# A change to a kernel

A Trainium2 kernel in raw Bass. Each change is traced through the code before it is run; then its result is given, and at the end why.

## The inputs

From the reference program:

~~~python
kernel_name = 'mk_vit_tower_d1_tok_img768_r4_45f281'
~~~

The reference program's inputs, by name, type and shape:

~~~text
x: float32 [32, 3, 64, 64]
L0_tok_W: float32 [192, 768]
L0_tok_b: float32 [192]
L0_attn_W_in: float32 [192, 768]
L0_attn_b_in: float32 [768]
L0_attn_conv_w: float32 [384, 1, 4]
L0_attn_conv_b: float32 [384]
L0_attn_W_x: float32 [384, 32]
L0_attn_b_x: float32 [32]
L0_attn_W_dt: float32 [384, 384]
L0_attn_b_dt: float32 [384]
L0_attn_W_out: float32 [384, 192]
L0_attn_b_out: float32 [192]
L0_ffn_ln1_w: float32 [192]
L0_ffn_ln1_b: float32 [192]
L0_ffn_ln2_w: float32 [192]
L0_ffn_ln2_b: float32 [192]
L0_ffn_attn_qkv_w: float32 [192, 576]
L0_ffn_attn_qkv_b: float32 [576]
L0_ffn_attn_proj_w: float32 [192, 192]
L0_ffn_attn_proj_b: float32 [192]
L0_ffn_w_g: float32 [192, 8]
L0_ffn_exp_fc_w: float32 [8, 192, 768]
L0_ffn_exp_fc_b: float32 [8, 1, 768]
L0_ffn_exp_proj_w: float32 [8, 768, 192]
L0_ffn_exp_proj_b: float32 [8, 1, 192]
~~~

## The kernel

This version passes the check below. Parts that the changes do not touch are left out, as marked.

~~~python
from contextlib import ExitStack
import numpy as np
import concourse.bass as bass
from concourse import mybir
from concourse.alu_op_type import AluOpType as ALU
F32 = mybir.dt.float32
BF16 = mybir.dt.bfloat16
I32 = mybir.dt.int32
ACT = mybir.ActivationFunctionType
AX_X = mybir.AxisListType.X
P = 128
B, T = 32, 16
N = B * T
NT = N // P
BT = P // T
D = 192
HALF = D // 2
PIX = 768
KP = PIX // P
PIECES = 6
INNER = 384
KI = INNER // P
S = 8
SS = S * S
TAPS = 4
HEADS, DH = 12, 16
HH = HEADS // 2
PAIR = 2 * DH
PAIRS = HALF // PAIR
E, TOPK = 8, 2
CAP = 160
CAP += CAP % 2
assert CAP == int(TOPK * 1.25 * N / E)
M2 = CAP // 2
QUAD = 4
REST = CAP - P
assert REST * QUAD == P
HB = 5
F = 768
KF = F // P
J = TOPK * NT
EPS = 1e-5
NEG = -1.0e30
ZERO = 256
WIN = INNER + S
PP_BIN, PP_CW, PP_CB, PP_FCB = 0, KI, KI + KI * TAPS, 2 * KI + KI * TAPS
PP_W = PP_FCB + E * KF
QP_L1W, QP_L1B, QP_L2W, QP_L2B, QP_QB, QP_KB, QP_W = 0, 2, 4, 6, 8, 10, 12
SP_DT, SP_C, SP_Z, SP_W = 0, 1, 2, 3
C_ID, C_TRI, C_ONE = 0, P, 2 * P
C_CM = 3 * P
C_TOKEN = C_CM + T
C_SLOT = C_TOKEN + NT * E * 3
C_BF = C_SLOT + CAP
C_HM = C_BF
C_BM = C_HM + 2
C_CHOICE = C_BM + 2
C_SEL = C_CHOICE + J * E
C_HALF = C_SEL + P
C_HOLE = C_HALF + 2 * NT
C_NHOLE = C_HOLE + E + E // QUAD
C_W = C_NHOLE + E + E // QUAD
PARTS = 3
NOWHERE = 1000.0
OUTPUTS = []
for e in range(E):
    OUTPUTS.append((e, e))
    if e % QUAD == QUAD - 1:
        OUTPUTS.append((e - QUAD + 1, e))
WARM = (6, 24, 4, 8, 6, 20, 4, 12, 6)
def constants():
    c = np.zeros((P, C_W), np.float32)
    p = np.arange(P)
    c[:, C_ID:C_ID + P] = np.eye(P)
    c[:, C_TRI:C_TRI + P] = p[:, None] < p[None, :]
    c[:, C_ONE:C_ONE + P] = 1.0
    c[:HALF, C_CM:C_CM + T] = np.where(np.arange(T)[None, :] <= (p[:HALF] % T)[:, None], 0.0, NEG)
    c[:, C_BM:C_BM + 2] = p[:, None] // T % 2 == np.arange(2)[None, :]
    c[:, C_HM:C_HM + 2] = c[:, C_BM:C_BM + 2] * DH ** -0.5
    token = c[:, C_TOKEN:C_TOKEN + NT * E * 3].reshape(P, NT, E, 3)
    token[..., 0] = p[:, None, None]
    token[..., 1] = 1.0
    token[..., 2] = np.arange(NT)[None, :, None] * P
    c[:, C_TOKEN:C_TOKEN + NT * E * 3] = token.reshape(P, -1)
    c[:, C_SLOT:C_SLOT + CAP] = np.arange(CAP)
    c[:, C_CHOICE:C_CHOICE + J * E] = np.tile(np.arange(E), J)
    hole = J * P + np.arange(len(OUTPUTS))[None, :] * P + p[:, None]
    c[:, C_HOLE:C_HOLE + len(OUTPUTS)] = hole
    c[:, C_NHOLE:C_NHOLE + len(OUTPUTS)] = -hole
    c[:S, C_SEL + SS:C_SEL + 2 * SS] = np.arange(SS)[None, :] // S == np.arange(S)[:, None]
    c[:, C_HALF:C_HALF + 2 * NT] = -0.5
    return c
def vit_block(nc, patches, tok_w, w_in, w_z, w_state, w_out, qkv_w, proj_w, gate_w, fc_w, pj_w,
              pp, qp, sp_par, rows, pj_b, consts, out):
    ctx = ExitStack()
    with ctx:
        def sb(name, shape, dt=F32):
            return ctx.enter_context(nc.sbuf_tensor(name, shape, dt))
        def sem(name):
            return ctx.enter_context(nc.semaphore(name))
        choice_out = nc.dram_tensor("choice_out", (J * P + len(OUTPUTS) * P, D), F32).ap()
        bank = [ctx.enter_context(nc.psum_tensor(f"bank{i}", [P, 512], F32)) for i in range(8)]
        cst = sb("cst", [P, C_W])
        cstb = sb("cstb", [P, C_BF], BF16)
        ppt = sb("ppt", [P, PP_W])
        qpt = sb("qpt", [HALF, QP_W])
        spt = sb("spt", [P, SP_W])
        row = sb("row", [P, 4, D])
        pjb = sb("pjb", [P, E + E // QUAD, D])
        pat = sb("pat", [P, KP, N])
        tokw = sb("tokw", [P, KP, D])
# ... lines 112 to 116 left out
        projw = sb("projw", [HALF, 2, D])
# ... lines 118 to 124 left out
        xp = sb("xp", [P, NT, D])
        x1 = sb("x1", [P, NT, D])
# ... lines 127 to 130 left out
        xT = sb("xT", [HALF, 2, N])
        conv = sb("conv", [P, 2, KI, N])
        xc = sb("xc", [P, KI, N])
# ... lines 134 to 140 left out
        qbm = sb("qbm", [HALF, 2])
        kT = sb("kT", [HALF, 2, N])
        hid = sb("hid", [P, HB, KF, CAP])
        flat_hid = hid[:, :, :, :].rearrange("p b f s -> p (b f s)")
        qx = flat_hid[0:HALF, 0:4 * N].rearrange("p (c b a q) -> p c b a q", c=2, b=B, a=2)
        px = flat_hid[:, 4 * N:4 * N + NT * HEADS * 2 * T].rearrange("p (t h a q) -> p t h a q", t=NT, h=HEADS, a=2)
        v = sb("v", [P, NT, HEADS, DH + 1])
        nmax = sb("nmax", [HALF, 2, B])
        prob = xc[0:HALF, 0:2, :]
        den = sb("den", [P, NT, HEADS])
        o = tokw[:, 0:NT, :]
        oT = kT
        top = sb("top", [P, NT, 8])
        chosen = sb("chosen", [P, NT, 8], mybir.dt.uint32)
        hotb = sb("hotb", [P, J, E], BF16)
        gap = sb("gap", [P, NT])
        wgt = sb("wgt", [P, J])
        pos = sb("pos", [P, J, E])
# ... lines 159 to 174 left out
        ident = cst[:, C_ID:C_ID + P]
        hmask = cst[0:HALF, C_HM:C_HM + 2]
        bmask = cst[:, C_BM:C_BM + 2]
        in_tok = [sem(f"in_tok{i}") for i in range(PIECES)]
        in_cst, in_small, in_ssm, in_rows, in_attn, in_zero = (sem(n) for n in (
            "in_cst", "in_small", "in_ssm", "in_rows", "in_attn", "in_zero"))
        in_fc = [sem(f"in_fc{e}") for e in range(E)]
        in_pj = [sem(f"in_pj{e}") for e in range(E)]
        in_pjb = sem("in_pjb")
        zeros_ready, zero_rows = sem("zeros_ready"), sem("zero_rows")
        cstb_ready = sem("cstb_ready")
        tok_acc, ln_T, xz_acc, st_acc, ssm_acc, qk_acc, v_acc, s_acc, p_T, o_acc, o_T, x1_acc = (sem(n) for n in (
            "tok_acc", "ln_T", "xz_acc", "st_acc", "ssm_acc", "qk_acc", "v_acc", "s_acc", "p_T", "o_acc", "o_T",
            "x1_acc"))
        lg_acc, pos_acc, xb_acc, fc_acc, pj_acc = (sem(n) for n in ("lg_acc", "pos_acc", "xb_acc", "fc_acc", "pj_acc"))
        ln_ready, xT_act, xT_dve, conv_in, conv_out, xc_ready, small_ready = (sem(n) for n in (
            "ln_ready", "xT_act", "xT_dve", "conv_in", "conv_out", "xc_ready", "small_ready"))
        sz_ready, xrep_ready, decay_ready, g_ready, hb_ready, h_ready = (sem(n) for n in (
            "sz_ready", "xrep_ready", "decay_ready", "g_ready", "hb_ready", "h_ready"))
        qx_act, qx_dve, kT_ready, v_ready, shifted, prob_ready, px_ready, o_ready, oT_act, oT_dve = (
            sem(n) for n in ("qx_act", "qx_dve", "kT_ready", "v_ready", "shifted", "prob_ready", "px_ready",
                             "o_ready", "oT_act", "oT_dve"))
        xpb_ready, h2_ready, base_ready, gap_ready, wgt_ready, hotb_ready, put_ready, oh_ready = (sem(n) for n in (
            "xpb_ready", "h2_ready", "base_ready", "gap_ready", "wgt_ready", "hotb_ready", "put_ready",
            "oh_ready"))
        part_act, part_pool, bcw_ready, token_ready = (sem(n) for n in ("part_act", "part_pool", "bcw_ready", "token_ready"))
        scattered, xbT_ready, hid_ready, y_ready, res_ready, stored = (
            sem(n) for n in ("scattered", "xbT_ready", "hid_ready", "y_ready", "res_ready", "stored"))
        gathered = [sem(f"gathered{t}") for t in range(NT)]
        dve_step, pool_step = sem("dve_step"), sem("pool_step")
        ln_pool, x1_ready, put_sum = sem("ln_pool"), sem("x1_ready"), sem("put_sum")
        ones_ready, var_ready, rstd_ready = sem("ones_ready"), sem("var_ready"), sem("rstd_ready")
        block = ctx.enter_context(nc.Block())
        @block.sync
        def _(sync):
            for i in range(PIECES):
                k = slice(i * KP // PIECES, (i + 1) * KP // PIECES)
                sync.dma_start(pat[:, k, :], patches[:, k, :]).then_inc(in_tok[i], 16)
            sync.dma_start(win[:], w_in).then_inc(in_ssm, 16)
            sync.dma_start(winz[:], w_z).then_inc(in_ssm, 16)
            sync.dma_start(wst[:], w_state).then_inc(in_ssm, 16)
            sync.dma_start(wout[:], w_out).then_inc(in_ssm, 16)
            sync.dma_start(qkvw[:], qkv_w).then_inc(in_attn, 16)
            sync.dma_start(projw[:], proj_w).then_inc(in_attn, 16)
            sync.dma_start(gatew[:], gate_w).then_inc(in_attn, 16)
            sync.wait_ge(zeros_ready, 1)
            sync.dma_start(choice_out[0:J * P, :].rearrange("(p n) d -> p (n d)", p=P).rearrange(
                "p (r z) -> p r z", z=ZERO), zeros[:].unsqueeze(1).to_broadcast([P, J * D // ZERO, ZERO])).then_inc(
                    zero_rows, 16)
            for e in range(E):
                sync.dma_start(fcw[:, e, :, :], fc_w[:, e, :, :]).then_inc(in_fc[e], 16)
                sync.dma_start(pjw[:, e, :, :], pj_w[:, e, :, :]).then_inc(in_pj[e], 16)
            sync.wait_ge(scattered, 16 * len(OUTPUTS))
            for t in range(NT):
                sync.dma_start(got[:, t:J:NT, :], choice_out[0:J * P, :].rearrange("(j p) d -> p j d", p=P)[
                    :, t:J:NT, :]).then_inc(gathered[t], 16)
            for t in range(NT):
                sync.wait_ge(res_ready, t + 1)
                sync.dma_start(out[t * P:(t + 1) * P, :], h2[:, t, :]).then_inc(stored, 16)
            sync.wait_ge(stored, 16 * NT)
        @block.gpsimd
        def _(pool):
            steps = [0]
            def step(ins):
                steps[0] += 1
                ins.then_inc(pool_step, 1)
                pool.wait_ge(pool_step, steps[0])
            nc.gpsimd.memset(zeros[:], 0.0).then_inc(zeros_ready, 1)
            nc.gpsimd.memset(v[:, :, :, DH:DH + 1], 1.0).then_inc(ones_ready, 1)
            def rstd_of(n, width):
                pool.wait_ge(var_ready, n)
                nc.gpsimd.tensor_tensor(rstd[:, 0:width], ve[:, 0:width], cst[:, C_HALF:C_HALF + width],
                                        ALU.pow).then_inc(rstd_ready, 1)
            def rows_of_last_tile(src, to, factor):
                nc.gpsimd.tensor_scalar(to[:, NT - 1, :], src[:, NT - 1, :], mv[:, NT - 1, 0:1],
                                        rstd[:, factor * NT + NT - 1:factor * NT + NT], ALU.subtract,
                                        ALU.mult).then_inc(ln_pool, 1)
            pool.wait_ge(in_cst, 16)
            rstd_of(1, NT)
            pool.wait_ge(rstd_ready, 1)
            rows_of_last_tile(h, xh, 0)
            pool.wait_ge(in_rows, 16)
            pool.wait_ge(ln_ready, NT - 1)
            pool.wait_ge(ln_pool, 1)
            nc.gpsimd.tensor_tensor(h[:], h[:], row[:, 1:2, :].to_broadcast([P, NT, D]), ALU.add).then_inc(hb_ready, 1)
            rstd_of(2, 2 * NT)
            pool.wait_ge(rstd_ready, 2)
            rows_of_last_tile(h2, xh, 0)
            for t in range(NT):
                ins = nc.gpsimd.tensor_scalar(xp[:, t, :], h2[:, t, :], mv[:, t, 0:1], rstd[:, NT + t:NT + t + 1],
                                              ALU.subtract, ALU.mult)
            step(ins)
            nc.gpsimd.tensor_tensor(xp[:], xp[:], row[:, 3:4, :].to_broadcast([P, NT, D]), ALU.add).then_inc(xpb_ready, 1)
            rstd_of(3, NT)
            pool.wait_ge(rstd_ready, 3)
            rows_of_last_tile(x1, xh, 0)
            pool.wait_ge(part_act, 1)
            nc.gpsimd.tensor_tensor(left, xh[:], parts[:, 0, :, :], ALU.subtract).then_inc(part_pool, 1)
            pool.wait_ge(part_act, 2)
            pool.wait_ge(part_pool, 1)
            nc.gpsimd.tensor_tensor(parts[:, 2, :, :], left, parts[:, 1, :, :], ALU.subtract).then_inc(part_pool, 1)
            nc.gpsimd.tensor_tensor(h2[:], h2[:], x1[:], ALU.add).then_inc(base_ready, 1)
            pool.wait_ge(zero_rows, 16)
            for n in range(len(OUTPUTS)):
                pool.wait_ge(put_ready, n + 1)
                pool.wait_ge(y_ready, n + 1)
                nc.gpsimd.indirect_dma_start(
                    out=choice_out, out_offset=bass.IndirectOffsetOnAxis(ap=put[:, n:n + 1], axis=0),
                    in_=y_rows[:, n, :], in_offset=None).then_inc(scattered, 16)
        @block.scalar
        def _(act):
# ... lines 286 to 289 left out
            act.dma_start(ppt[:], pp).then_inc(in_small, 16)
            act.dma_start(qpt[:], qp).then_inc(in_small, 16)
            act.dma_start(spt[:], sp_par).then_inc(in_small, 16)
            act.dma_start(row[:], rows.partition_broadcast(P)).then_inc(in_rows, 16)
            act.dma_start(pjb[:, 0:E, :], pj_b.partition_broadcast(P)).then_inc(in_pjb, 16)
            for e in range(E):
# ... lines 296 to 298 left out
            act.wait_ge(in_cst, 16)
            nc.scalar.activation(cstb[:], cst[:, 0:C_BF], ACT.Copy).then_inc(cstb_ready, 1)
            act.wait_ge(ln_T, 1)
            nc.scalar.activation(xT[:, 0, :], bank[4][0:HALF, :], ACT.Copy).then_inc(xT_act, 1)
            act.wait_ge(bcw_ready, 1)
            for m in range(KI):
                act.wait_ge(xz_acc, m + 1)
                nc.scalar.activation(conv[:, 0, m, :], bank[(6 + m) % 8][:], ACT.Identity,
                                     bias=ppt[:, PP_BIN + m:PP_BIN + m + 1]).then_inc(conv_in, 1)
                own = PP_CW + m * TAPS + TAPS - 1
                nc.scalar.activation(conv[:, 1, m, :], bank[(6 + m) % 8][:], ACT.Identity, scale=ppt[:, own:own + 1],
                                     bias=bcw[:, m:m + 1]).then_inc(conv_in, 1)
            act.wait_ge(xz_acc, KI + 1)
            nc.scalar.activation(sz[:], bank[1][0:SS, :], ACT.Silu, bias=spt[0:SS, SP_Z:SP_Z + 1]).then_inc(sz_ready, 1)
            for m in range(KI):
                act.wait_ge(conv_out, m + 1)
                nc.scalar.activation(xc[:, m, :], conv[:, 1, m, :], ACT.Silu,
                                     bias=ppt[:, PP_CB + m:PP_CB + m + 1]).then_inc(xc_ready, 1)
            act.wait_ge(st_acc, 1)
            nc.scalar.activation(xrep[SS:2 * SS, :], bank[4][SS:2 * SS, :], ACT.Copy).then_inc(xrep_ready, 1)
            act.wait_ge(st_acc, 2)
            act.wait_ge(small_ready, 2)
            nc.scalar.activation(decay[:], bank[2][0:SS, :], ACT.Sigmoid, scale=-1.0, bias=ndtb[:]).then_inc(decay_ready, 1)
            act.wait_ge(ln_T, 3)
            nc.scalar.activation(xT[:, 0, :], bank[1][0:HALF, :], ACT.Identity, scale=qpt[:, QP_L1W:QP_L1W + 1],
                                 bias=qpt[:, QP_L1B:QP_L1B + 1]).then_inc(xT_act, 1)
            act.wait_ge(qk_acc, 1)
            act.wait_ge(small_ready, 2)
            for a in range(2):
                nc.scalar.activation(qx[:, 0, :, a, :], bank[3][0:HALF, :].rearrange("p (b q) -> p b q", b=B),
                                     ACT.Identity, scale=hmask[:, a:a + 1], bias=qbm[:, a:a + 1]).then_inc(qx_act, 1)
            for c in range(2):
                act.wait_ge(qk_acc, c + 3)
                nc.scalar.activation(kT[:, c, :], bank[5 + c][0:HALF, :], ACT.Identity,
                                     bias=qpt[:, QP_KB + c:QP_KB + c + 1]).then_inc(kT_ready, 1)
            for c in range(2):
                act.wait_ge(shifted, c + 1)
                nc.scalar.activation(prob[:, c, :], prob[:, c, :], ACT.Exp).then_inc(prob_ready, 1)
            act.wait_ge(o_T, 1)
            nc.scalar.activation(oT[:, 0, :], bank[3][0:HALF, :], ACT.Copy).then_inc(oT_act, 1)
            act.wait_ge(ln_T, 5)
            nc.scalar.activation(xT[:, 0, :], bank[1][0:HALF, :], ACT.Identity, scale=qpt[:, QP_L2W:QP_L2W + 1],
                                 bias=qpt[:, QP_L2B:QP_L2B + 1]).then_inc(xT_act, 1)
            act.wait_ge(ln_ready, 3 * (NT - 1))
            act.wait_ge(ln_pool, 3)
            nc.scalar.activation(parts[:, 0, :, :], xh[:], ACT.Copy).then_inc(part_act, 1)
            act.wait_ge(part_pool, 1)
            nc.scalar.activation(parts[:, 1, :, :], left, ACT.Copy).then_inc(part_act, 1)
            act.wait_ge(gap_ready, 1)
            for k in range(TOPK):
                nc.scalar.activation(wgt[:, k * NT:(k + 1) * NT], gap[:], ACT.Sigmoid,
                                     scale=(1.0, -1.0)[k]).then_inc(wgt_ready, 1)
            for e in range(E):
                for m in range(2):
# ... lines 353 to 357 left out
                    for n in range(KF // 2):
                        f = m * KF // 2 + n
                        nc.scalar.activation(
                            hid[:, e % HB, f, :], bank[2 * (e % 2) + m][:, n * CAP:(n + 1) * CAP], ACT.Gelu,
                            bias=ppt[:, PP_FCB + e * KF + f:PP_FCB + e * KF + f + 1]).then_inc(hid_ready, 1)
        @block.tensor
        def _(pe):
            mm = nc.tensor.matmul
            def keep_warm(to, n):
                for _ in range(n):
                    mm(to[:], zeros_b[:, 0:P], zeros_b[:], start=True, stop=True)
            def transpose_halves(to, src, signal, ready):
                for c in range(2):
                    for t in range(NT):
                        if c == 0:
                            ready(t)
                        ins = nc.tensor.transpose(to[c][0:HALF, t * P:(t + 1) * P], src[:, t, c * HALF:(c + 1) * HALF],
                                                  ident)
                    ins.then_inc(signal, 1)
            def normalised(n):
                def ready(t):
                    if t < NT - 1:
                        pe.wait_ge(ln_ready, n * (NT - 1) + t + 1)
                    else:
                        pe.wait_ge(ln_pool, n + 1)
                return ready
# ... lines 384 to 403 left out
            for m in range(KI):
                for c in range(2):
                    ins = mm(bank[(6 + m) % 8][:], win[:, c, m * P:(m + 1) * P], xT[:, c, :], start=(c == 0), stop=(c == 1))
                ins.then_inc(xz_acc, 1)
            for c in range(2):
                ins = mm(bank[1][0:SS, :], winz[:, c, :], xT[:, c, :], start=(c == 0), stop=(c == 1))
            ins.then_inc(xz_acc, 1)
            keep_warm(bank[3], WARM[3])
            pe.wait_ge(xc_ready, 1)
            mm(bank[4][:], cst[0:S, C_SEL:C_SEL + P], xc[0:S, 0, :], start=True, stop=True).then_inc(st_acc, 1)
            for k in range(KI):
                pe.wait_ge(xc_ready, k + 1)
                ins = mm(bank[2][:], wst[:, k, 0:2 * SS], xc[:, k, :], start=(k == 0), stop=(k == KI - 1))
            ins.then_inc(st_acc, 1)
            for k in range(KI):
                ins = mm(bank[3][0:SS, :], wst[:, k, 2 * SS:3 * SS], xc[:, k, :], start=(k == 0), stop=(k == KI - 1))
            ins.then_inc(st_acc, 1)
            keep_warm(bank[0], WARM[4])
            pe.wait_ge(g_ready, 1)
            for t in range(NT):
                mm(bank[(5 + t) % 8][:, 0:D], cz[:, t * P:(t + 1) * P], wout[:], start=True, stop=True).then_inc(ssm_acc, 1)
            keep_warm(bank[3], WARM[5])
            transpose_halves((bank[1], bank[2]), xh, ln_T, normalised(1))
# ... lines 427 to 430 left out
            for kind in range(2):
                for c in range(2):
                    at = kind * D + c * HALF
                    for k in range(2):
                        ins = mm(bank[3 + 2 * kind + c][0:HALF, :], qkvw[:, k, at:at + HALF], xT[:, k, :],
                                 start=(k == 0), stop=(k == 1))
                    ins.then_inc(qk_acc, 1)
            for t in range(NT):
                for k in range(2):
                    ins = mm(bank[(7, 0)[t // 2]][:, (t % 2) * D:(t % 2 + 1) * D], xT[:, k, t * P:(t + 1) * P],
                             qkvw[:, k, 2 * D:3 * D], start=(k == 0), stop=(k == 1))
                ins.then_inc(v_acc, 1)
            pe.wait_ge(cstb_ready, 1)
            for c in range(2):
                mm(bank[1 + c][0:HALF, :], cstb[0:HALF, C_ID:C_ID + HALF],
                   cstb[0:HALF, C_CM:C_CM + T].unsqueeze(1).to_broadcast([HALF, B, T]), start=True, stop=False,
                   skip_group_check=True)
                pe.wait_ge((qx_act, qx_dve)[c], 2)
                pe.wait_ge(kT_ready, c + 1)
                for b in range(B):
                    for i in range(PAIRS):
                        r = slice(i * PAIR, (i + 1) * PAIR)
                        ins = mm(bank[1 + c][r, b * T:(b + 1) * T], qx[r, c, b, :, :].rearrange("p h q -> p (h q)"),
                                 kT[r, c, b * T:(b + 1) * T], start=False, stop=(b == B - 1), skip_group_check=True,
                                 tile_position=(i * PAIR, i * PAIR))
                ins.then_inc(s_acc, 1)
            for c in range(2):
                pe.wait_ge(prob_ready, c + 1)
                for t in range(NT):
                    ins = nc.tensor.transpose(bank[3 + t][:, c * HALF:(c + 1) * HALF], prob[:, c, t * P:(t + 1) * P],
                                              ident[0:HALF, 0:HALF])
                    if c == 1:
                        ins.then_inc(p_T, 1)
            pe.wait_ge(ones_ready, 1)
            pe.wait_ge(v_ready, NT)
            for t in range(NT):
                pe.wait_ge(px_ready, t + 1)
                for hd in range(HEADS):
                    for i in range(P // PAIR):
                        r = slice(i * PAIR, (i + 1) * PAIR)
                        ins = mm(bank[(7 + t) % 8][r, hd * (DH + 1):(hd + 1) * (DH + 1)],
                                 px[r, t, hd, :, :].rearrange("p b q -> p (b q)"), v[r, t, hd, :], start=True, stop=True,
                                 tile_position=(i * PAIR, i * PAIR))
                ins.then_inc(o_acc, 1)
            transpose_halves((bank[3], bank[4]), o, o_T, lambda t: pe.wait_ge(o_ready, t + 1))
            pe.wait_ge(oT_act, 1)
            pe.wait_ge(oT_dve, 1)
            for t in range(NT):
                for k in range(2):
                    ins = mm(bank[(5 + t) % 8][:, 0:D], oT[:, k, t * P:(t + 1) * P], projw[:, k, :],
                             start=(k == 0), stop=(k == 1))
                ins.then_inc(x1_acc, 1)
            keep_warm(bank[3], WARM[7])
            transpose_halves((bank[1], bank[2]), xh, ln_T, normalised(2))
            pe.wait_ge(xT_act, 3)
            pe.wait_ge(xT_dve, 3)
            for t in range(NT):
                for k in range(2):
                    for j in range(QUAD):
# ... lines 490 to 525 left out
            def hidden(e):
                pe.wait_ge(xbT_ready, 2 * (e + 1))
                pe.wait_ge(in_fc[e], 16)
                if e >= 2:
                    pe.wait_ge(hid_ready, KF * (e - 1))
                for f in range(KF):
                    to = bank[2 * (e % 2) + f // (KF // 2)][:, f % (KF // 2) * CAP:(f % (KF // 2) + 1) * CAP]
                    for c in range(2):
                        ins = mm(to, fcw[:, e, c, f * P:(f + 1) * P], xbT[:, e % 2, c, :], start=(c == 0), stop=(c == 1))
                    if f % (KF // 2) == KF // 2 - 1:
                        ins.then_inc(fc_acc, 1)
# ... lines 537 to 567 left out
        def _(dve):
            V = nc.vector
            steps, sums = [0], [0]
            def step(ins):
                steps[0] += 1
                ins.then_inc(dve_step, 1)
                dve.wait_ge(dve_step, steps[0])
            norms = [0]
            def layer_norm(src, to, both=False, added=None):
                for t in range(NT):
                    if added:
                        added(t)
                    ins = V.bn_stats(st[:, t, :], src[:, t, :])
                step(ins)
                for t in range(NT):
                    ins = V.bn_aggr(mv[:, t, :], st[:, t, :])
                step(ins)
                if both:
                    V.tensor_scalar(ve[:, 0:NT], mv[:, :, 1], 1.0 + EPS, EPS * EPS, ALU.mult, ALU.add)
                    V.tensor_scalar(ve[:, NT:2 * NT], mv[:, :, 1], EPS, None, ALU.add).then_inc(var_ready, 1)
                else:
                    V.tensor_scalar(ve[:, 0:NT], mv[:, :, 1], EPS, None, ALU.add).then_inc(var_ready, 1)
                norms[0] += 1
                dve.wait_ge(rstd_ready, norms[0])
                for t in range(NT - 1):
                    V.tensor_scalar(to[:, t, :], src[:, t, :], mv[:, t, 0:1], rstd[:, t:t + 1],
                                    ALU.subtract, ALU.mult).then_inc(ln_ready, 1)
            dve.wait_ge(in_rows, 16)
            def add_b(t):
                dve.wait_ge(tok_acc, t + 1)
                V.tensor_tensor(h[:, t, :], bank[t][:, 0:D], row[:, 0, :], ALU.add).then_inc(h_ready, 1)
                dve.wait_ge(h_ready, t + 1)
            layer_norm(h, xh, added=add_b)
            dve.wait_ge(in_small, 48)
            dve.wait_ge(in_cst, 16)
            V.tensor_scalar(ndtb[:], spt[0:SS, SP_DT:SP_DT + 1], -1.0, None, ALU.mult).then_inc(small_ready, 1)
            cw = ppt[:, PP_CW:PP_CW + KI * TAPS].rearrange("p (m s) -> p m s", m=KI)[:, :, TAPS - 1]
            V.tensor_tensor(bcw[:], ppt[:, PP_BIN:PP_BIN + KI], cw, ALU.mult).then_inc(bcw_ready, 1)
            dve.wait_ge(ln_T, 2)
            V.tensor_copy(xT[:, 1, :], bank[5][0:HALF, :]).then_inc(xT_dve, 1)
            V.tensor_scalar(qbm[:], hmask, qpt[:, QP_QB:QP_QB + 1], None, ALU.mult).then_inc(small_ready, 1)
            for m in range(KI):
                dve.wait_ge(conv_in, 2 * (m + 1))
# ... lines 611 to 619 left out
            dve.wait_ge(xrep_ready, 1)
            dve.wait_ge(st_acc, 2)
            V.scalar_tensor_tensor(bx[:], bank[2][SS:2 * SS, :], spt[SS:2 * SS, SP_DT:SP_DT + 1], xrep[SS:2 * SS, :],
                                   ALU.add, ALU.mult)
            dve.wait_ge(decay_ready, 1)
            step(V.memset(decay[:].rearrange("p (b t) -> p b t", b=B)[:, :, 0:1], 0.0))
            step(V.tensor_tensor_scan(hs, decay[:], bx[:], 0.0, ALU.mult, ALU.add))
            dve.wait_ge(st_acc, 3)
            dve.wait_ge(sz_ready, 1)
            step(V.scalar_tensor_tensor(cz[:], bank[3][0:SS, :], spt[0:SS, SP_C:SP_C + 1], sz[:], ALU.add, ALU.mult))
            V.tensor_tensor(cz[:], hs, cz[:], ALU.mult).then_inc(g_ready, 1)
            dve.wait_ge(hb_ready, 1)
            def add_ssm(t):
                dve.wait_ge(ssm_acc, t + 1)
                V.tensor_tensor(h2[:, t, :], bank[(5 + t) % 8][:, 0:D], h[:, t, :], ALU.add).then_inc(h2_ready, 1)
                dve.wait_ge(h2_ready, t + 1)
            layer_norm(h2, xh, both=True, added=add_ssm)
            dve.wait_ge(ln_T, 4)
            V.tensor_scalar(xT[:, 1, :], bank[2][0:HALF, :], qpt[:, QP_L1W + 1:QP_L1W + 2], qpt[:, QP_L1B + 1:QP_L1B + 2],
                            ALU.mult, ALU.add).then_inc(xT_dve, 1)
            dve.wait_ge(qk_acc, 2)
            for a in range(2):
                V.tensor_scalar(qx[:, 1, :, a, :], bank[4][0:HALF, :].rearrange("p (b q) -> p b q", b=B),
                                qpt[:, QP_QB + 1:QP_QB + 2], hmask[:, a:a + 1], ALU.add, ALU.mult).then_inc(qx_dve, 1)
            for t in range(NT):
                dve.wait_ge(v_acc, 2 * (t // 2) + 2)
                V.tensor_tensor(v[:, t, :, 0:DH], bank[(7, 0)[t // 2]][:, (t % 2) * D:(t % 2 + 1) * D].rearrange(
                    "p (h d) -> p h d", h=HEADS), row[:, 2, :].rearrange("p (h d) -> p h d", h=HEADS),
                    ALU.add).then_inc(v_ready, 1)
            for c in range(2):
                dve.wait_ge(s_acc, c + 1)
                scores = bank[1 + c][0:HALF, :].rearrange("p (b k) -> p b k", b=B)
                step(V.tensor_reduce(nmax[:, c, :], scores, AX_X, ALU.max))
                V.tensor_tensor(prob[:, c, :].rearrange("p (b k) -> p b k", b=B), scores,
                                nmax[:, c, :].unsqueeze(2).to_broadcast([HALF, B, T]), ALU.subtract).then_inc(shifted, 1)
            for t in range(NT):
                dve.wait_ge(p_T, t + 1)
                V.tensor_tensor(px[:, t, :, :, :],
                                bank[3 + t][:, 0:D].rearrange("p (h q) -> p h q", h=HEADS).unsqueeze(2).to_broadcast(
                                    [P, HEADS, 2, T]),
                                bmask.unsqueeze(1).unsqueeze(3).to_broadcast([P, HEADS, 2, T]),
                                ALU.mult).then_inc(px_ready, 1)
            for t in range(NT):
                dve.wait_ge(o_acc, t + 1)
                ot = bank[(7 + t) % 8][:, 0:HEADS * (DH + 1)].rearrange("p (h d) -> p h d", h=HEADS)
                step(V.reciprocal(den[:, t, :], ot[:, :, DH]))
                V.tensor_tensor(o[:, t, :].rearrange("p (h d) -> p h d", h=HEADS), ot[:, :, 0:DH],
                                den[:, t, :].unsqueeze(2).to_broadcast([P, HEADS, DH]), ALU.mult).then_inc(o_ready, 1)
            dve.wait_ge(o_T, 2)
            V.tensor_copy(oT[:, 1, :], bank[4][0:HALF, :]).then_inc(oT_dve, 1)
            dve.wait_ge(xpb_ready, 1)
            def add_attention(t):
                dve.wait_ge(x1_acc, t + 1)
                V.tensor_tensor(x1[:, t, :], bank[(5 + t) % 8][:, 0:D], xp[:, t, :], ALU.add).then_inc(x1_ready, 1)
                dve.wait_ge(x1_ready, t + 1)
            layer_norm(x1, xh, added=add_attention)
            dve.wait_ge(ln_T, 6)
            V.tensor_scalar(xT[:, 1, :], bank[2][0:HALF, :], qpt[:, QP_L2W + 1:QP_L2W + 2], qpt[:, QP_L2B + 1:QP_L2B + 2],
                            ALU.mult, ALU.add).then_inc(xT_dve, 1)
            dve.wait_ge(lg_acc, 1)
            for t in range(NT):
# ... lines 681 to 689 left out
            ins.then_inc(hotb_ready, 1)
            V.tensor_tensor(gap[:], top[:, :, 0], top[:, :, 1], ALU.subtract).then_inc(gap_ready, 1)
            dve.wait_ge(hotb_ready, 1)
            V.scalar_tensor_tensor(token[:, :, :, 2], hotb[:, NT:J, :], float(N), token[:, :, :, 2],
                                   ALU.mult, ALU.add).then_inc(token_ready, 1)
            step(V.tensor_tensor(miss[:], hotb[:, 0:NT, :], hotb[:, NT:J, :], ALU.add))
            step(V.tensor_scalar(miss[:], miss[:], -NOWHERE, NOWHERE, ALU.mult, ALU.add))
# ... lines 697 to 700 left out
            def one_hot(e):
                if e >= 2:
                    dve.wait_ge(xb_acc, e - 1)
                for t in range(NT):
                    V.tensor_scalar(oh[:, e % 2, t, :], cstb[:, C_SLOT:C_SLOT + CAP], place[:, t, e:e + 1], None,
                                    ALU.is_equal).then_inc(oh_ready, 1)
            def affine(e):
                dve.wait_ge(xb_acc, e + 1)
                if e >= 2:
                    dve.wait_ge(fc_acc, 2 * (e - 1))
                for c in range(2):
                    V.tensor_scalar(xbT[:, e % 2, c, :], bank[5 + e % 2][0:HALF, c * CAP:(c + 1) * CAP],
                                    qpt[:, QP_L2W + c:QP_L2W + c + 1], qpt[:, QP_L2B + c:QP_L2B + c + 1],
                                    ALU.mult, ALU.add).then_inc(xbT_ready, 1)
            def rows_of_slots(e):
                j = e % QUAD
# ... lines 717 to 728 left out
            def outputs(n):
                dve.wait_ge(pj_acc, n + 1)
                first_e, last_e = OUTPUTS[n]
                own = first_e if first_e == last_e else E + first_e // QUAD
                V.tensor_tensor(y_rows[:, n, :], bank[(4, 7)[n % 2]][:, 0:D], pjb[:, own, :], ALU.add).then_inc(y_ready, 1)
# ... lines 734 to 757 left out
def kernel(x, L0_tok_W, L0_tok_b, L0_attn_W_in, L0_attn_b_in, L0_attn_conv_w, L0_attn_conv_b, L0_attn_W_x,
# ... lines 759 to 764 left out
    def a(v):
        return np.asarray(v)
    def halves(w):
        return a(w).reshape(2, HALF, -1).transpose(1, 0, 2)
    def chunks(w):
        w = a(w)
        return w.reshape(w.shape[0] // P, P, -1).transpose(1, 0, 2)
    def by_j(w):
        return np.tile(w, S)
    def by_i(w):
        return np.repeat(w, S, axis=-1)
# ... lines 776 to 812 left out
    for name, v in data.items():
        v = np.ascontiguousarray(v)
        arrays[f"in_{name}"] = v
        args.append(nc.dram_tensor(f"in_{name}", v.shape, mybir.dt.from_np(v.dtype), kind="ExternalInput").ap())
    args.append(nc.dram_tensor("out_0_dram", (N, D), F32, kind="ExternalOutput").ap())
# ... lines 818 to 821 left out
~~~

## The check

Each version is built for the chip and then run in the instruction-level simulator with its race detector on. The run must end, and the outputs must be finite and agree with the reference within bounds. A version can fail by a data race, a semaphore race, a deadlock, NaN or inf, wrong values, a read of memory that it has not written, or a refusal by the build. The simulator fills memory that was never written with NaN and refuses most reads of bytes that still belong to an earlier tile.

## Change 1, to the kernel above

~~~diff
--- before.py
+++ after.py
@@ -27,6 +27,10 @@
 HH = HEADS // 2
 PAIR = 2 * DH
 PAIRS = HALF // PAIR
+U = 2
+UB, UN = B // U, N // U
+UT = NT // U
+IP = P // PAIR
 E, TOPK = 8, 2
 CAP = 160
 CAP += CAP % 2
@@ -67,7 +71,9 @@
     OUTPUTS.append((e, e))
     if e % QUAD == QUAD - 1:
         OUTPUTS.append((e - QUAD + 1, e))
-WARM = (6, 24, 4, 8, 6, 20, 4, 12, 6)
+WARM = (6, 24, 4, 8, 6, 20, 4, 12, 6, 3, 4, 4, 4, 2, 4)
+O_BANK = ((7, 0, 3, 4), (1, 2, 5, 6))
+X1_BANK = (7, 0, 3, 4)
 def constants():
     c = np.zeros((P, C_W), np.float32)
     p = np.arange(P)
@@ -144,12 +150,13 @@
         flat_hid = hid[:, :, :, :].rearrange("p b f s -> p (b f s)")
         qx = flat_hid[0:HALF, 0:4 * N].rearrange("p (c b a q) -> p c b a q", c=2, b=B, a=2)
         px = flat_hid[:, 4 * N:4 * N + NT * HEADS * 2 * T].rearrange("p (t h a q) -> p t h a q", t=NT, h=HEADS, a=2)
-        v = sb("v", [P, NT, HEADS, DH + 1])
-        nmax = sb("nmax", [HALF, 2, B])
-        prob = xc[0:HALF, 0:2, :]
-        den = sb("den", [P, NT, HEADS])
-        o = tokw[:, 0:NT, :]
-        oT = kT
+        v = sb("v", [P, NT, D])
+        top_score = sb("top_score", [HALF, 2 * UB])
+        total = sb("total", [HALF, U, 2 * UB])
+        prob = xc[0:HALF, 0:U, :]
+        o_half = tokw[0:HALF, :, :].rearrange("p k d -> p (k d)")[:, 0:2 * N].rearrange(
+            "p (u i n) -> p u i n", u=U, i=IP)
+        oT = xT[:, :, :].rearrange("p c n -> p (c n)").rearrange("p (k i n) -> p k i n", k=2 * NT, i=IP)
         top = sb("top", [P, NT, 8])
         chosen = sb("chosen", [P, NT, 8], mybir.dt.uint32)
         hotb = sb("hotb", [P, J, E], BF16)
@@ -183,17 +190,16 @@
         in_pjb = sem("in_pjb")
         zeros_ready, zero_rows = sem("zeros_ready"), sem("zero_rows")
         cstb_ready = sem("cstb_ready")
-        tok_acc, ln_T, xz_acc, st_acc, ssm_acc, qk_acc, v_acc, s_acc, p_T, o_acc, o_T, x1_acc = (sem(n) for n in (
-            "tok_acc", "ln_T", "xz_acc", "st_acc", "ssm_acc", "qk_acc", "v_acc", "s_acc", "p_T", "o_acc", "o_T",
-            "x1_acc"))
+        tok_acc, ln_T, xz_acc, st_acc, ssm_acc, qk_acc, v_acc, s_acc, p_T, o_acc, x1_acc = (sem(n) for n in (
+            "tok_acc", "ln_T", "xz_acc", "st_acc", "ssm_acc", "qk_acc", "v_acc", "s_acc", "p_T", "o_acc", "x1_acc"))
         lg_acc, pos_acc, xb_acc, fc_acc, pj_acc = (sem(n) for n in ("lg_acc", "pos_acc", "xb_acc", "fc_acc", "pj_acc"))
         ln_ready, xT_act, xT_dve, conv_in, conv_out, xc_ready, small_ready = (sem(n) for n in (
             "ln_ready", "xT_act", "xT_dve", "conv_in", "conv_out", "xc_ready", "small_ready"))
         sz_ready, xrep_ready, decay_ready, g_ready, hb_ready, h_ready = (sem(n) for n in (
             "sz_ready", "xrep_ready", "decay_ready", "g_ready", "hb_ready", "h_ready"))
-        qx_act, qx_dve, kT_ready, v_ready, shifted, prob_ready, px_ready, o_ready, oT_act, oT_dve = (
-            sem(n) for n in ("qx_act", "qx_dve", "kT_ready", "v_ready", "shifted", "prob_ready", "px_ready",
-                             "o_ready", "oT_act", "oT_dve"))
+        qx_act, qx_dve, kT_act, kT_dve, v_ready, shifted, exp_ready, prob_ready, px_act, px_dve, o_ready, oT_ready = (
+            sem(n) for n in ("qx_act", "qx_dve", "kT_act", "kT_dve", "v_ready", "shifted", "exp_ready", "prob_ready",
+                             "px_act", "px_dve", "o_ready", "oT_ready"))
         xpb_ready, h2_ready, base_ready, gap_ready, wgt_ready, hotb_ready, put_ready, oh_ready = (sem(n) for n in (
             "xpb_ready", "h2_ready", "base_ready", "gap_ready", "wgt_ready", "hotb_ready", "put_ready",
             "oh_ready"))
@@ -203,7 +209,9 @@
         gathered = [sem(f"gathered{t}") for t in range(NT)]
         dve_step, pool_step = sem("dve_step"), sem("pool_step")
         ln_pool, x1_ready, put_sum = sem("ln_pool"), sem("x1_ready"), sem("put_sum")
-        ones_ready, var_ready, rstd_ready = sem("ones_ready"), sem("var_ready"), sem("rstd_ready")
+        var_ready, rstd_ready = sem("var_ready"), sem("rstd_ready")
+        def pT(t):
+            return bank[5 + t // UT][:, t % UT * D:(t % UT + 1) * D].rearrange("p (h q) -> p h q", h=HEADS)
         block = ctx.enter_context(nc.Block())
         @block.sync
         def _(sync):
@@ -240,7 +248,6 @@
                 ins.then_inc(pool_step, 1)
                 pool.wait_ge(pool_step, steps[0])
             nc.gpsimd.memset(zeros[:], 0.0).then_inc(zeros_ready, 1)
-            nc.gpsimd.memset(v[:, :, :, DH:DH + 1], 1.0).then_inc(ones_ready, 1)
             def rstd_of(n, width):
                 pool.wait_ge(var_ready, n)
                 nc.gpsimd.tensor_tensor(rstd[:, 0:width], ve[:, 0:width], cst[:, C_HALF:C_HALF + width],
@@ -327,15 +334,28 @@
             for a in range(2):
                 nc.scalar.activation(qx[:, 0, :, a, :], bank[3][0:HALF, :].rearrange("p (b q) -> p b q", b=B),
                                      ACT.Identity, scale=hmask[:, a:a + 1], bias=qbm[:, a:a + 1]).then_inc(qx_act, 1)
-            for c in range(2):
-                act.wait_ge(qk_acc, c + 3)
-                nc.scalar.activation(kT[:, c, :], bank[5 + c][0:HALF, :], ACT.Identity,
-                                     bias=qpt[:, QP_KB + c:QP_KB + c + 1]).then_inc(kT_ready, 1)
-            for c in range(2):
-                act.wait_ge(shifted, c + 1)
-                nc.scalar.activation(prob[:, c, :], prob[:, c, :], ACT.Exp).then_inc(prob_ready, 1)
-            act.wait_ge(o_T, 1)
-            nc.scalar.activation(oT[:, 0, :], bank[3][0:HALF, :], ACT.Copy).then_inc(oT_act, 1)
+            act.wait_ge(qk_acc, 3)
+            nc.scalar.activation(kT[:, 0, :], bank[5][0:HALF, :], ACT.Identity,
+                                 bias=qpt[:, QP_KB:QP_KB + 1]).then_inc(kT_act, 1)
+            def spread_probabilities(t):
+                act.wait_ge(p_T, t + 1)
+                for a in range(2):
+                    nc.scalar.activation(px[:, t, :, a, :], pT(t), ACT.Copy, scale=bmask[:, a:a + 1]).then_inc(
+                        px_act, 1)
+            def outputs_of_even_heads(u):
+                act.wait_ge(o_acc, u + 1)
+                for i in range(IP):
+                    nc.scalar.activation(o_half[:, u, i, :], bank[O_BANK[u][i]][0:HALF, 0:P], ACT.Copy,
+                                         scale=bmask[0:HALF, 0:1]).then_inc(o_ready, 1)
+            act.wait_ge(shifted, 1)
+            nc.scalar.activation(prob[:, 0, :], prob[:, 0, :], ACT.Exp).then_inc(exp_ready, 1)
+            for t in range(NT // U):
+                spread_probabilities(t)
+            act.wait_ge(shifted, 2)
+            nc.scalar.activation(prob[:, 1, :], prob[:, 1, :], ACT.Exp).then_inc(exp_ready, 1)
+            outputs_of_even_heads(0)
+            spread_probabilities(NT - 1)
+            outputs_of_even_heads(1)
             act.wait_ge(ln_T, 5)
             nc.scalar.activation(xT[:, 0, :], bank[1][0:HALF, :], ACT.Identity, scale=qpt[:, QP_L2W:QP_L2W + 1],
                                  bias=qpt[:, QP_L2B:QP_L2B + 1]).then_inc(xT_act, 1)
@@ -435,52 +455,81 @@
                         ins = mm(bank[3 + 2 * kind + c][0:HALF, :], qkvw[:, k, at:at + HALF], xT[:, k, :],
                                  start=(k == 0), stop=(k == 1))
                     ins.then_inc(qk_acc, 1)
-            for t in range(NT):
+            def values(t):
                 for k in range(2):
                     ins = mm(bank[(7, 0)[t // 2]][:, (t % 2) * D:(t % 2 + 1) * D], xT[:, k, t * P:(t + 1) * P],
                              qkvw[:, k, 2 * D:3 * D], start=(k == 0), stop=(k == 1))
                 ins.then_inc(v_acc, 1)
             pe.wait_ge(cstb_ready, 1)
-            for c in range(2):
-                mm(bank[1 + c][0:HALF, :], cstb[0:HALF, C_ID:C_ID + HALF],
+            for u in range(U):
+                mm(bank[1 + u][0:HALF, :], cstb[0:HALF, C_ID:C_ID + HALF],
                    cstb[0:HALF, C_CM:C_CM + T].unsqueeze(1).to_broadcast([HALF, B, T]), start=True, stop=False,
                    skip_group_check=True)
-                pe.wait_ge((qx_act, qx_dve)[c], 2)
-                pe.wait_ge(kT_ready, c + 1)
-                for b in range(B):
-                    for i in range(PAIRS):
-                        r = slice(i * PAIR, (i + 1) * PAIR)
-                        ins = mm(bank[1 + c][r, b * T:(b + 1) * T], qx[r, c, b, :, :].rearrange("p h q -> p (h q)"),
-                                 kT[r, c, b * T:(b + 1) * T], start=False, stop=(b == B - 1), skip_group_check=True,
-                                 tile_position=(i * PAIR, i * PAIR))
-                ins.then_inc(s_acc, 1)
-            for c in range(2):
-                pe.wait_ge(prob_ready, c + 1)
-                for t in range(NT):
-                    ins = nc.tensor.transpose(bank[3 + t][:, c * HALF:(c + 1) * HALF], prob[:, c, t * P:(t + 1) * P],
-                                              ident[0:HALF, 0:HALF])
-                    if c == 1:
-                        ins.then_inc(p_T, 1)
-            pe.wait_ge(ones_ready, 1)
-            pe.wait_ge(v_ready, NT)
-            for t in range(NT):
-                pe.wait_ge(px_ready, t + 1)
-                for hd in range(HEADS):
-                    for i in range(P // PAIR):
-                        r = slice(i * PAIR, (i + 1) * PAIR)
-                        ins = mm(bank[(7 + t) % 8][r, hd * (DH + 1):(hd + 1) * (DH + 1)],
-                                 px[r, t, hd, :, :].rearrange("p b q -> p (b q)"), v[r, t, hd, :], start=True, stop=True,
-                                 tile_position=(i * PAIR, i * PAIR))
+            values(0)
+            for u in range(U):
+                for c in range(2):
+                    if u == 0:
+                        pe.wait_ge((qx_act, qx_dve)[c], 2)
+                        pe.wait_ge((kT_act, kT_dve)[c], 1)
+                    for n in range(UB):
+                        b = u * UB + n
+                        at = c * UN + n * T
+                        for i in range(PAIRS):
+                            r = slice(i * PAIR, (i + 1) * PAIR)
+                            ins = mm(bank[1 + u][r, at:at + T], qx[r, c, b, :, :].rearrange("p h q -> p (h q)"),
+                                     kT[r, c, b * T:(b + 1) * T], start=False, stop=(c == 1 and n == UB - 1),
+                                     skip_group_check=True, tile_position=(i * PAIR, i * PAIR))
+                        if n == UB - 1 and c == 1:
+                            ins.then_inc(s_acc, 1)
+                        if n == UB // 2 and 2 * u + c < NT - 1:
+                            values(2 * u + c + 1)
+                        if 2 * u + c == NT - 1 and n in (4, 12):
+                            keep_warm(bank[3], WARM[9])
+            def transpose_probabilities(u):
+                pe.wait_ge(prob_ready, u + 1)
+                for t in range(u * UT, (u + 1) * UT):
+                    for c in range(2):
+                        at = c * UN + t % UT * P
+                        to = t % UT * D + c * HALF
+                        ins = nc.tensor.transpose(bank[5 + u][:, to:to + HALF], prob[:, u, at:at + P],
+                                                  ident[0:HALF, 0:HALF])
+                    ins.then_inc(p_T, 1)
+            def attend(u):
+                for t in range(u * UT, (u + 1) * UT):
+                    if t == NT - 2:
+                        pe.wait_ge(px_dve, 1)
+                    else:
+                        pe.wait_ge(px_act, 2 * min(t + 1, NT - 1))
+                for t in range(u * UT, (u + 1) * UT):
+                    for pair in range(HEADS // 2):
+                        c, g = pair // PAIRS, pair % PAIRS
+                        for i in range(IP):
+                            r = slice(i * PAIR, (i + 1) * PAIR)
+                            ins = mm(bank[O_BANK[u][i]][g * PAIR:(g + 1) * PAIR, 0:2 * P].rearrange(
+                                         "p (h k n) -> p h k n", h=2, k=2 * UT)[:, :, t % UT * 2 + c, :],
+                                     v[r, t, pair * PAIR:(pair + 1) * PAIR],
+                                     px[r, t, 2 * pair:2 * pair + 2, :, :].rearrange("p h a q -> p h (a q)"),
+                                     start=True, stop=True, tile_position=(i * PAIR, g * PAIR))
                 ins.then_inc(o_acc, 1)
-            transpose_halves((bank[3], bank[4]), o, o_T, lambda t: pe.wait_ge(o_ready, t + 1))
-            pe.wait_ge(oT_act, 1)
-            pe.wait_ge(oT_dve, 1)
-            for t in range(NT):
-                for k in range(2):
-                    ins = mm(bank[(5 + t) % 8][:, 0:D], oT[:, k, t * P:(t + 1) * P], projw[:, k, :],
-                             start=(k == 0), stop=(k == 1))
-                ins.then_inc(x1_acc, 1)
-            keep_warm(bank[3], WARM[7])
+            def project_attention(u):
+                pe.wait_ge(oT_ready, IP * (u + 1))
+                for t in range(u * UT, (u + 1) * UT):
+                    for k in range(2):
+                        ins = mm(bank[X1_BANK[t]][:, 0:D], oT[:, 2 * t + k, :, :].rearrange("p i n -> p (i n)"), projw[:, k, :],
+                                 start=(k == 0), stop=(k == 1))
+                    ins.then_inc(x1_acc, 1)
+            keep_warm(bank[3], WARM[10])
+            transpose_probabilities(0)
+            pe.wait_ge(v_ready, 2)
+            keep_warm(bank[3], WARM[11])
+            attend(0)
+            keep_warm(bank[6], WARM[12])
+            transpose_probabilities(1)
+            project_attention(0)
+            pe.wait_ge(px_act, 2 * (NT - 1))
+            attend(1)
+            project_attention(1)
+            keep_warm(bank[5], WARM[7])
             transpose_halves((bank[1], bank[2]), xh, ln_T, normalised(2))
             pe.wait_ge(xT_act, 3)
             pe.wait_ge(xT_dve, 3)
@@ -641,36 +690,49 @@
             for a in range(2):
                 V.tensor_scalar(qx[:, 1, :, a, :], bank[4][0:HALF, :].rearrange("p (b q) -> p b q", b=B),
                                 qpt[:, QP_QB + 1:QP_QB + 2], hmask[:, a:a + 1], ALU.add, ALU.mult).then_inc(qx_dve, 1)
-            for t in range(NT):
-                dve.wait_ge(v_acc, 2 * (t // 2) + 2)
-                V.tensor_tensor(v[:, t, :, 0:DH], bank[(7, 0)[t // 2]][:, (t % 2) * D:(t % 2 + 1) * D].rearrange(
-                    "p (h d) -> p h d", h=HEADS), row[:, 2, :].rearrange("p (h d) -> p h d", h=HEADS),
-                    ALU.add).then_inc(v_ready, 1)
-            for c in range(2):
-                dve.wait_ge(s_acc, c + 1)
-                scores = bank[1 + c][0:HALF, :].rearrange("p (b k) -> p b k", b=B)
-                step(V.tensor_reduce(nmax[:, c, :], scores, AX_X, ALU.max))
-                V.tensor_tensor(prob[:, c, :].rearrange("p (b k) -> p b k", b=B), scores,
-                                nmax[:, c, :].unsqueeze(2).to_broadcast([HALF, B, T]), ALU.subtract).then_inc(shifted, 1)
-            for t in range(NT):
-                dve.wait_ge(p_T, t + 1)
-                V.tensor_tensor(px[:, t, :, :, :],
-                                bank[3 + t][:, 0:D].rearrange("p (h q) -> p h q", h=HEADS).unsqueeze(2).to_broadcast(
-                                    [P, HEADS, 2, T]),
-                                bmask.unsqueeze(1).unsqueeze(3).to_broadcast([P, HEADS, 2, T]),
-                                ALU.mult).then_inc(px_ready, 1)
-            for t in range(NT):
-                dve.wait_ge(o_acc, t + 1)
-                ot = bank[(7 + t) % 8][:, 0:HEADS * (DH + 1)].rearrange("p (h d) -> p h d", h=HEADS)
-                step(V.reciprocal(den[:, t, :], ot[:, :, DH]))
-                V.tensor_tensor(o[:, t, :].rearrange("p (h d) -> p h d", h=HEADS), ot[:, :, 0:DH],
-                                den[:, t, :].unsqueeze(2).to_broadcast([P, HEADS, DH]), ALU.mult).then_inc(o_ready, 1)
-            dve.wait_ge(o_T, 2)
-            V.tensor_copy(oT[:, 1, :], bank[4][0:HALF, :]).then_inc(oT_dve, 1)
+            dve.wait_ge(qk_acc, 4)
+            V.tensor_scalar(kT[:, 1, :], bank[6][0:HALF, :], qpt[:, QP_KB + 1:QP_KB + 2], None, ALU.add).then_inc(kT_dve, 1)
+            def copy_values(g):
+                dve.wait_ge(v_acc, 2 * g + 2)
+                V.tensor_tensor(v[:, 2 * g:2 * g + 2, :], bank[(7, 0)[g]][:, 0:2 * D].rearrange(
+                    "p (t d) -> p t d", t=2), row[:, 2:3, :].to_broadcast([P, 2, D]), ALU.add).then_inc(v_ready, 1)
+            def shift(u):
+                dve.wait_ge(s_acc, u + 1)
+                scores = bank[1 + u][0:HALF, :].rearrange("p (b k) -> p b k", k=T)
+                step(V.tensor_reduce(top_score[:], scores, AX_X, ALU.max))
+                V.tensor_tensor(prob[:, u, :].rearrange("p (b k) -> p b k", k=T), scores,
+                                top_score[:].unsqueeze(2).to_broadcast([HALF, 2 * UB, T]), ALU.subtract).then_inc(
+                                    shifted, 1)
+            def normalise(u):
+                dve.wait_ge(exp_ready, u + 1)
+                weights = prob[:, u, :].rearrange("p (b k) -> p b k", k=T)
+                step(V.tensor_reduce(total[:, u, :], weights, AX_X, ALU.add))
+                step(V.reciprocal(total[:, u, :], total[:, u, :]))
+                V.tensor_tensor(weights, weights, total[:, u, :].unsqueeze(2).to_broadcast([HALF, 2 * UB, T]),
+                                ALU.mult).then_inc(prob_ready, 1)
+            def outputs_of_odd_heads(u):
+                for i in range(IP):
+                    dve.wait_ge(o_ready, IP * u + i + 1)
+                    V.scalar_tensor_tensor(oT[:, u * 2 * UT:(u + 1) * 2 * UT, i, :],
+                                           bank[O_BANK[u][i]][0:HALF, P:2 * P].rearrange("p (k n) -> p k n", k=2 * UT),
+                                           bmask[0:HALF, 1:2],
+                                           o_half[:, u, i, :].rearrange("p (k n) -> p k n", k=2 * UT), ALU.mult, ALU.add).then_inc(oT_ready, 1)
+            copy_values(0)
+            shift(0)
+            normalise(0)
+            copy_values(1)
+            shift(1)
+            normalise(1)
+            outputs_of_odd_heads(0)
+            dve.wait_ge(p_T, NT - 1)
+            V.tensor_tensor(px[:, NT - 2, :, :, :],
+                            pT(NT - 2).unsqueeze(2).to_broadcast([P, HEADS, 2, T]),
+                            bmask.unsqueeze(1).unsqueeze(3).to_broadcast([P, HEADS, 2, T]), ALU.mult).then_inc(px_dve, 1)
+            outputs_of_odd_heads(1)
             dve.wait_ge(xpb_ready, 1)
             def add_attention(t):
                 dve.wait_ge(x1_acc, t + 1)
-                V.tensor_tensor(x1[:, t, :], bank[(5 + t) % 8][:, 0:D], xp[:, t, :], ALU.add).then_inc(x1_ready, 1)
+                V.tensor_tensor(x1[:, t, :], bank[X1_BANK[t]][:, 0:D], xp[:, t, :], ALU.add).then_inc(x1_ready, 1)
                 dve.wait_ge(x1_ready, t + 1)
             layer_norm(x1, xh, added=add_attention)
             dve.wait_ge(ln_T, 6)
~~~

### Trace

1. Hunks in order.
 - Constants: U=2, UB=16, UN=256, UT=2, IP=4; WARM grows to 15 entries; O_BANK and X1_BANK are new.
 - Buffers: `v` loses its ones column. `top_score` and `total` replace `nmax` and `den`. `o_half` lies over tokw and `oT` over xT.
 - Semaphores: o_T, kT_ready, px_ready, oT_act, oT_dve and ones_ready go; kT_act, kT_dve, exp_ready, px_act, px_dve and oT_ready come. `pT(t)` names bank 5+t//2.
 - Pool: the ones memset goes.
 - Act: kT half 0, px for t=0,1,3, exp, and even heads.
 - PE: values interleaved with scores, then transposes, attend and projection by halves u.
 - DVE: kT half 1, value copies, shift, normalise, odd heads, px for t=2, and x1 from X1_BANK.

2. Do removed signals leave a wait behind? `pe.wait_ge(ones_ready, 1)` goes with its memset, and the o_T, oT_act and oT_dve waits go with their increments. The kT waits become `(kT_act, kT_dve)[c], 1`, one increment each. No printed wait is orphaned.

3. Shapes of the views. tokw holds 6*192 = 1152 columns, and o_half takes 1024 as 2 x 4 x 128. xT holds 1024, which is 8 x 4 x 32 for oT. hid holds 5*6*160 = 4800, and qx plus px take 2048 + 1536 = 3584. All fit. Whether a left-out line also aliases tokw's last columns is not visible.

4. Scores. For u=0, c=0, n=0, b is 0 and columns are 0:16 of bank 1; at u=1, c=1, n=15, b is 31 and columns are 496:512 of bank 2. The mask matmul sets bits over all 512 columns of 96 partitions, and the score matmuls use start=False, so they add. values(1), (2), (3) follow n=8 of the first three passes and write banks 7, 0, 0. These are not the score banks, so no score bits are cleared. keep_warm goes to bank 3 at n=4 and 12 of the last pass, after qx_act reached 2. s_acc rises once per u, as `shift` expects.

5. DVE order against deadlock. copy_values(0) needs v_acc 2, and values(1) is issued in pass 0. shift(0) needs s_acc 1; normalise(0) needs exp_ready 1, which Act gives after shifted 1. copy_values(1) needs v_acc 4, issued in pass 2, before PE waits prob_ready 1. attend(0) needs v_ready 2 and px_act 4; Act's two spreads give 4. Exp 1 follows them and frees normalise(1). Even heads 0 need o_acc 1, odd heads 0 need o_ready 1 to 4, projection 0 needs oT_ready 4. px_dve comes after p_T 3, and attend(1) takes px_dve 1 and px_act 6. The chain ends.

6. Attend arithmetic. The output view is 2 x 4 x 32 of 256 columns; for t=0, pair 0, k=0; for t=1, pair 5, c=1, g=2 and k=3. Moving px is 32 x (2, 32) and stationary v is 32 x 32. Rows 0:16 of each block are right in the h=0 columns and rows 16:32 in the h=1 columns. Act keeps the first with bmask column 0, and DVE adds the second with column 1. oT index 2t+c then matches `oT[:, 2 * t + k, :, :]`. All 96 rows by 256 columns are written before being read. Row tile i always goes to its own bank, so different row tiles do not meet in one bank here.

7. Softmax. total is reduced, inverted and applied with `step` waits between. top_score is reused for u=1 only after normalise(0), whose exp_ready follows shifted 1. The mask is finite, so no inf arises. `bmask` scale is a [P,1] pointer, which the Trainium skill's ScalarE page allows for an ACTIVATE in general; whether the builder limits it for Copy is not stated.

8. Reuse of the output banks. Banks 7 and 0 are read by copy_values, covered by `pe.wait_ge(v_ready, 2)`. Banks 3 and 4 were read for qx, covered by the qx waits. In attend(1), banks 1 and 2 are covered by prob_ready 2, bank 5 by px_act 4, and bank 6 by px_dve 1 with px_act 6. Projection waits oT_ready, which follows both readers. xT's overwrite through oT follows o_acc, issued after values(3). Even and odd heads alternate safely: DVE enters bank i after Act's o_ready for it.

9. Is bank 5 shared at the transposes? PE, u=0: t=0 fills columns 0:192 of bank 5, then `ins.then_inc(p_T, 1)` gives 1; t=1 goes on to columns 192:384 of the same bank with no wait between. Act holds `act.wait_ge(p_T, t + 1)`, so for t=0 it starts at p_T=1 and reads all 128 partitions of bank 5. Nothing holds PE's two t=1 transposes until that read ends, and nothing holds Act until p_T=2. The columns are disjoint, but the PSUM page of the Trainium skill says a TensorE write and a ScalarE read in one bank and quadrant collide whether or not their columns overlap. Act has just issued exp 0 and has no other work there, so it is ready.

10. The same for bank 6, u=1. DVE's `dve.wait_ge(p_T, NT - 1)` passes at 3 and reads bank 6 columns 0:192, while PE may still write t=3 at 192:384. Act's spread(3) passes at p_T=4 and reads bank 6 too. No wait ties Act's spread(3) to px_dve, so the two reads are also unordered. The same page counts read against read on one bank and quadrant as a collision.

11. Does a later wait order these? `px_act` and `px_dve` bind PE only before attend, after all the transposes. Within the pair no line closes it. By contrast, `dve.wait_ge(v_acc, 2 * g + 2)` waits for both halves of its bank, and the old transposes gave each t its own bank. The suspicion stands.

12. Weighing. Arithmetic, semaphore counts and buffer reuse hold up in the printed lines. What remains is the unordered PE write against Act read in bank 5, met first, then PE, DVE and Act in bank 6. The forecast is a PSUM bank conflict at Act's first px copy. The doubt is whether the detector works by bank or only by overlapping bytes; by bytes alone the version would be expected to pass.

Verdict before the run: it fails with a data race (chance of passing: 42 in 100).

### Result

The version failed with a data race.

~~~text
PsumBankConflict: PSUM bank conflict (core 0): Activation READ(bank5) and the earlier PE WRITE(bank5) both use PSUM bank 5, partitions 0-31, and nothing orders them: the earlier instruction is PE instruction #355 and engine Activation is only synchronized with PE instructions through #353.
Prior Instruction I-729 :  PE Matmult out=[dt.float32@bank5_set+288:[[512, 128], [1, 96]]] in=[dt.float32@cst_set:[[880, 96], [1, 96]], dt.float32@xc_set+384:[[1536, 96], [1, 128]]] start_tensor_calc=True stop_tensor_calc=True is_transpose=True tile_size=(128, 128) tile_position=(0, 0)  update:S[p_T]++1
Current Instruction I-240 : ACT Activation wait:S[p_T]>=1 out=[dt.float32@hid_set+2048:[[4800, 128], [32, 12], [1, 16]]] in=[dt.float32@bank5_set:[[512, 128], [1, 192]], 0, dt.float32@cst_set+658:[[880, 128], [1, 1]], 0] func=ActivationFunctionType.Copy  update:S[px_act]++1
~~~

## Trying a fix

Step 9: offset 288 in bank 5 is the t=1, c=1 transpose, PE #355; Act's read at p_T>=1 is ordered only through #353. Act and DVE must wait for both tiles of a half. For step 10's paired reads of bank 6, `px_dve` must precede Act's.

~~~diff
--- before.py
+++ after.py
@@ -339,5 +339,5 @@
                                  bias=qpt[:, QP_KB:QP_KB + 1]).then_inc(kT_act, 1)
             def spread_probabilities(t):
-                act.wait_ge(p_T, t + 1)
+                act.wait_ge(p_T, UT * (t // UT + 1))
                 for a in range(2):
                     nc.scalar.activation(px[:, t, :, a, :], pT(t), ACT.Copy, scale=bmask[:, a:a + 1]).then_inc(
@@ -355,4 +355,5 @@
             nc.scalar.activation(prob[:, 1, :], prob[:, 1, :], ACT.Exp).then_inc(exp_ready, 1)
             outputs_of_even_heads(0)
+            act.wait_ge(px_dve, 1)
             spread_probabilities(NT - 1)
             outputs_of_even_heads(1)
@@ -725,5 +726,5 @@
             normalise(1)
             outputs_of_odd_heads(0)
-            dve.wait_ge(p_T, NT - 1)
+            dve.wait_ge(p_T, NT)
             V.tensor_tensor(px[:, NT - 2, :, :, :],
                             pT(NT - 2).unsqueeze(2).to_broadcast([P, HEADS, 2, T]),
~~~

Bank 5 is read only after p_T 2 and bank 6 only after p_T 4, with DVE's read before Act's. No cycle arises: PE issues both transposes of a half without waiting between them, and DVE's px write needs only o_ready 4, which Act gives before its new wait. A fault hidden behind the first one, in the attend tiles or the reused buffers, is the remaining risk. Chance of passing: 84 in 100.

The patched version passed the check.

The run confirms that no bank conflict or deadlock remains in simulation; it was not run on a chip. The `px_dve` wait was not tested alone. The patch cures the fault, giving up the overlap of first-tile reads with second-tile writes. "must wait" is too strong: separate banks would also do. "must precede" is too strong as well: the rule asks only that the two reads of bank 6 be ordered, in either order. "needs only o_ready 4" is false: the px write also waits for `p_T` 4, hence `prob_ready` 2; Act's second exp precedes the new wait.

## Why change 1 failed

The PSUM page of the Trainium skill decides it: two engines are kept apart by bank and 32-partition quadrant, not by column. Before the change, `bank[3 + t]` gave each tile its own bank, `p_T` rose only at c == 1, and DVE was the only reader.

A chip would be exposed too: the page measured a TensorE write against a ScalarE read at disjoint columns raising `PSUM_COLLISION` with wrong read data when they overlap in time. This kernel on a chip: not run.

The trace in hindsight. The forecast was right, and step 9 decided it. The result settles step 12's doubt: the detector works by bank, since Act's columns 0:192 and PE's 288:384 do not overlap. Step 10's second fault, in bank 6, is not reported by the message; the patched version orders it by `p_T` 4 and `px_dve` 1. Recounted: 1152 columns of tokw, 1024 for `o_half`, 3584 of 4800 in hid, `px_act` 4 and 6. One clause of step 11 is false: `px_act` does not bind PE only after all the transposes, since `attend(0)` waits `px_act` 4 before the transposes of u=1. Its conclusion stands, because no wait falls between the two tiles of one half. Step 3 left tokw's aliases open for want of unprinted lines; step 7 left the Copy scale open, and the message shows that instruction built with its `cst_set+658` pointer.

To carry over. When a change packs several tiles into one PSUM bank and signals each tile separately, check that any two accesses by different engines to one bank and quadrant are ordered, two reads included. Either the reader of the first tile waits for the last write into that bank, or the write of the next tile waits for that reader; disjoint columns do not help.
